# A change to a kernel

A Trainium2 kernel in raw Bass. Each change is traced through the code before it is run; then its result is given, and at the end why.

## The inputs

The reference program's inputs, by name, type and shape:

~~~text
x: float32 [4, 256, 256]
itok_BxS_13_99985: int32 [4, 256]
ctx_2048: float32 [4, 256, 256]
itok_BxS_0_1023: int32 [4, 256]
mask_BxSx4224_bf0: bool [4, 256, 528]
L0_ffn_gate_w: float32 [256, 768]
L0_ffn_up_w: float32 [256, 768]
L0_ffn_down_w: float32 [768, 256]
L0_ffn_gate_scale: float32 [768]
L0_ffn_up_scale: float32 [768]
L0_ffn_down_scale: float32 [256]
L1_ffn_w1: float32 [704, 256]
L1_ffn_w2: float32 [256, 704]
L1_ffn_w3: float32 [704, 256]
L2_xattn_wq: float32 [256, 256]
L2_xattn_wk: float32 [256, 256]
L2_xattn_wv: float32 [256, 256]
L2_xattn_wo: float32 [256, 256]
L2_ffn_gate_w: float32 [1024, 256]
L2_ffn_gate_b: float32 [1024]
L2_ffn_val_w: float32 [1024, 256]
L2_ffn_val_b: float32 [1024]
L2_ffn_out_w: float32 [256, 1024]
L2_ffn_out_b: float32 [256]
L3_xattn_W_kvc: float32 [256, 64]
L3_xattn_W_dq: float32 [256, 96]
L3_xattn_W_uq: float32 [96, 2048]
L3_xattn_W_qr: float32 [96, 1024]
L3_xattn_W_uk: float32 [64, 2048]
L3_xattn_W_kr: float32 [64, 64]
L3_xattn_W_uv: float32 [64, 2048]
L3_xattn_W_o: float32 [2048, 256]
L3_ffn_gate_w: float32 [256, 64]
L3_ffn_gate_proj_w: float32 [64, 256, 96]
L3_ffn_up_proj_w: float32 [64, 256, 96]
L3_ffn_down_proj_w: float32 [64, 96, 256]
~~~

## The kernel

This version passes the check below. Parts that the changes do not touch are left out, as marked.

~~~python
from contextlib import ExitStack
import numpy as np
import concourse.bass as bass
from concourse import mybir
F32 = mybir.dt.float32
F32R = mybir.dt.float32r
BF16 = mybir.dt.bfloat16
F16 = mybir.dt.float16
FP8 = mybir.dt.float8e4
I32 = mybir.dt.int32
U32 = mybir.dt.uint32
ALU = mybir.AluOpType
ACT = mybir.ActivationFunctionType
AX = mybir.AxisListType
P = 128
NT = 8
# ... lines 17 to 19 left out
HALF = 1536.0
MAGIC_HALF = MAGIC + 0x6600
FAR = -float(2.0 ** 100)
E7 = 64
CAP = 192
FIRST, LAST = 4, 62
ROW = D + 2 * E7
NONE = 8 * 1024
RSC = float(1.0 / np.sqrt(np.float32(32)))
SC4 = 1.0 / 16.0
SC6 = float(np.float32(1.0) / np.sqrt(np.float32(192)))
WN = (("w1", 1408, 704 * 256), ("w3", 1408, 704 * 256), ("w2", 1536, 704 * 256), ("g2", 2048, 1 << 18),
      ("v2", 2048, 1 << 18), ("o2", 2048, 1 << 18))
class Count:
    def __init__(self, sem, base):
        self.sem, self.base = sem, base
    def at(self, n):
        return self.sem, self.base + n
class Signals:
    def __init__(self, nc, ctx):
        self.nc, self.ctx = nc, ctx
        self.sems, self.value = {}, {}
    def __call__(self, name, n):
        if name not in self.sems:
            self.sems[name] = self.ctx.enter_context(self.nc.semaphore(name))
            self.value[name] = 0
        c = Count(self.sems[name], self.value[name])
        self.value[name] += n
        return c
class Mem:
    pass
class Room:
    def __init__(self, nc, at):
        self.nc, self.at = nc, at
    def __call__(self, name, shape, dt=F32):
        n = 1
        for d in shape[1:]:
            n *= d
        n *= {F32: 4, F32R: 4, I32: 4, U32: 4, BF16: 2, FP8: 1}[dt]
        t = self.nc.alloc_sbuf_tensor_at(name, shape, dt, offset=self.at)
        self.at += (n + 31) // 32 * 32
        assert self.at <= self.nc.sbuf_usable_end
        return t
def both(whole, low, a, e):
    whole.append(Room(a.nc, a.at)(f"w7f{e}", [P, 640]))
    low.append(a(f"w7l{e}", [P, 640], F32R))
NW, NX, NY = 12, 8, 4
def memory(nc, ctx, m):
    m.B = [ctx.enter_context(nc.psum_tensor(f"bank{i}", [P, 512], F32)) for i in range(8)]
    m.buf_in = nc.dram_tensor("slots_in", [E7 * CAP + 1024, ROW], F32, kind="Internal").ap()
    m.buf_out = nc.dram_tensor("rows_out", [NONE, D], F32, kind="Internal").ap()
    m.buf_bias = nc.dram_tensor("bias_parts", [3, 2048], BF16, kind="Internal").ap()
    a = Room(nc, (nc.sbuf_base + 31) // 32 * 32)
    m.X = a("X", [P, NT, D])
    hn = a.at
    m.HN = a("HN", [P, NT, D])
    m.ident, m.ones, m.before = [a(n, [P, P]) for n in ("ident", "ones", "before")]
    m.identb = a("identb", [P, P], BF16)
# ... lines 78 to 84 stand in the diff
    m.ids, m.seg = a("ids", [P, NT], I32), a("seg", [P, NT], I32)
    m.ge, m.em = a("ge", [P, 3, NT]), a("em", [P, 4, NT])
    m.HTh, m.HTl = [a("HT" + n, [P, 2, 1024], F32R) for n in "hl"]
    after_turned = a.at
    m.CTh, m.CTl = [a("CT" + n, [P, 4, 2, D], F32R) for n in "hl"]
    m.rsum = a("rsum", [P, 12])
    m.gw, m.rw = a("gw", [P, 6]), a("rw", [P, 6])
    m.bc = [a(f"bc{i}", [P, 2, 8]) for i in range(3)]
    m.bcp = a("bcp", [P, 3, 2, 8], BF16)
    ternary = a.at
    m.QW = {name: a("q_" + name, [P, cols], BF16) for name, cols, _ in WN}
    rest = a.at
    a = Room(nc, rest)
    m.CNh, m.CNl = [a("CN" + n, [P, NT, D], F32R) for n in "hl"]
    m.ax_at = (a.at, a.at + 8192)
    m.axh, m.axl = [a("x2" + n, [P, 4, 2 * D], F32R) for n in "hl"]
    second = a.at
    m.xraw = a("xraw", [P, 4, 2 * D])
    context = a.at
    m.CN = a("CN", [P, NT, D])
    m.CT = a("CT", [P, 4, 2, D])
    after_context = a.at
    m.w0 = a("w0", [P, 3, 1536], F32R)
    m.gs, m.us = a("gs", [P, 6]), a("us", [P, 6])
    m.dsb = a("dsb", [P, D])
    first = a.at
    a = Room(nc, first)
    m.w0raw = a("w0raw", [P, 3, 1536])
    m.w0q = a("w0q", [P, 3, 1536], FP8)
    m.sl = [a(f"sl{i}", [P, 512]) for i in range(2)]
    m.u0 = [a(f"u0{i}", [P, 2, 512]) for i in range(2)]
    m.u0h, m.u0l = [[a(f"u0{n}{i}", [P, 2, 512], F32R) for i in range(2)] for n in "hl"]
    a = Room(nc, first)
    m.sg0 = [a(f"sg{i}", [P, 512]) for i in range(2)]
    m.hf = [a(f"hf{i}", [P, 512]) for i in range(3)]
    m.hh, m.hl = [a("h" + n, [P, 9, 512], F32R) for n in "hl"]
    m.tmp = [a(f"tmp{i}", [P, D]) for i in range(2)]
    a = Room(nc, after_context)
    m.nm2 = [a(f"nm2{i}", [P, 2]) for i in range(6)]
    m.p2 = [a(f"p2{i}", [P, 2, 256]) for i in range(6)]
    m.hnsh, m.hnsl = [[a(f"hns{n}{i}", [P, D], F32R) for i in range(3)] for n in "hl"]
    over = Room(nc, context)
    m.pt2 = [over(f"pt2{i}", [P, 2, 256]) for i in range(4)] + [a(f"pt2{i}", [P, 2, 256]) for i in range(4, 8)]
    m.at2 = [a(f"at2{i}", [P, 256]) for i in range(2)]
    m.su2, m.ri2 = [[a(f"{n}2{i}", [P, 2, 4]) for i in range(2)] for n in ("su", "ri")]
    raws = a.at
    m.raw = [a(f"raw{i}", [P, 2048]) for i in range(3)]
    factors = second + 77952 + 4096 + 1024 + 512
    a = Room(nc, raws)
    m.f1 = ffn_memory(a, a, a, a, "l1f", 704, False)
    a = Room(nc, second)
    m.qth, m.qtl = [a("qt" + n, [P, 2, 1024], F32R) for n in "hl"]
    m.kth, m.ktl = [a("kt" + n, [P, 2, 1024], F32R) for n in "hl"]
    m.vnh, m.vnl = [a("vn" + n, [P, NT, D], F32R) for n in "hl"]
    m.p4 = [a(f"p4{i}", [P, 512]) for i in range(2)]
    m.pt4h, m.pt4l = [[a(f"pt4{n}{i}", [P, 4, 256], F32R) for i in range(2)] for n in "hl"]
    m.ot4h, m.ot4l = [[a(f"ot4{n}{i}", [P, 2, 256], F32R) for i in range(2)] for n in "hl"]
    m.nm4, m.bi4, m.su4, m.ri4 = [a(n, [P, NT]) for n in ("nm4", "bi4", "su4", "ri4")]
# ... lines 143 to 166 left out
    a.at = al.at
# ... lines 168 to 203 left out
    m.hT32 = Room(nc, hn)("hT32", [P, 2, 1024])
    m.row7 = a("row7", [P, NT, ROW])
    m.wt7 = m.row7[:, :, D:D + E7]
    m.rg = a("rg", [P, 2, 64])
    m.base7 = a("base7", [1, 128])
    m.lo7 = a("lo7", [P, NT, 64])
    m.mk7 = a("mk7", [P, NT * 64], BF16)
    m.oneb, m.beforeb = a("oneb", [P, P], BF16), a("beforeb", [P, P], BF16)
    m.sl7 = a("sl7", [P, NT, 64])
    m.m87, m.s87 = [a(n, [P, NT, 8]) for n in ("m87", "s87")]
    m.si7 = a("si7", [P, NT, 8], U32)
    m.ng7, m.sm7, m.r7 = [a(n, [P, NT]) for n in ("ng7", "sm7", "r7")]
    m.top7, m.fit7 = a("top7", [1, 1]), a("fit7", [1, 1], I32)
    assert a.at <= rest
    a = Room(nc, sixth)
    m.w7h.append(a("w7h3", [P, 640], F32R))
    both(m.w7f, m.w7l, a, 3)
    assert a.at <= seventh
    a = Room(nc, top)
    m.ex7, m.mr7 = a("ex7", [P, NT, 64]), a("mr7", [P, NT, 64])
    a = Room(nc, rest)
    for e in range(NW):
        m.w7h.append(a(f"w7h{FIRST + e}", [P, 640], F32R))
        both(m.w7f, m.w7l, a, FIRST + e)
    m.sg7 = [a(f"sg7{i}", [96, 512]) for i in range(3)]
    m.h7 = [a(f"h7{i}", [96, 512]) for i in range(3)]
    m.h7h, m.h7l = [[a(f"h7{n}{i}", [96, 512], F32R) for i in range(3)] for n in "hl"]
    assert a.at == rest + NW * 5120 + 12 * 2048
    m.xe7 = [a(f"xe7{i}", [96, 2, ROW]) for i in range(NX)]
    m.x7h, m.x7l = [[a(f"x7{n}{i}", [P, 2, CAP], F32R) for i in range(3)] for n in "hl"]
    m.ye7 = [a(f"ye7{i}", [96, 2, D]) for i in range(NY)]
    m.wv7 = a("wv7", [96, LAST - FIRST, 2])
    m.di7 = a("di7", [96, LAST - FIRST, 2], U32)
    assert a.at <= seventh
    a = Room(nc, rest)
    m.rw7 = [a(f"rw7{i}", [P, 8, D]) for i in range(6)]
    assert a.at <= rest + 10 * 5120
    a = Room(nc, rest + NW * 5120 + 18 * 2048)
    m.rw7 += [a(f"rw7{i}", [P, 8, D]) for i in range(6, NT)]
    assert a.at <= seventh
def ffn_memory(a, ax, ag, al, tag, hid, bias):
    f = Mem()
    nh, nk = hid // 2, (hid + 127) // 128
    f.mx, f.mc, f.rc, f.dg, f.du = [al(f"{tag}x{i}", [P, NT]) for i in range(5)]
    f.hmx, f.hmc, f.hrc, f.dh = [al(f"{tag}y{i}", [P, NT]) for i in range(4)]
    f.xf = [ax(f"{tag}xf{i}", [P, D]) for i in range(3)]
    f.xqt = [ax(f"{tag}xqt{i}", [P, 2, P], BF16) for i in range(2)]
    f.sg = [ag(f"{tag}sg{i}", [P, nh]) for i in range(2)]
    f.h = [a(f"{tag}h{i}", [P, hid]) for i in range(3)]
    f.hqt = [a(f"{tag}hqt{i}", [P, nk, P], BF16) for i in range(2)]
    if bias:
        f.r1, f.r2 = [al(f"{tag}r{i}", [P, NT]) for i in range(2)]
        f.r9 = al(f"{tag}r9", [P, NT, 9], BF16)
    return f
def mm3(T, out, lh, ll, rh, rl, first, last, **kw):
    T.matmul(out, lh, rh, start=first, stop=False, **kw)
    T.matmul(out, lh, rl, start=False, stop=False, **kw)
    return T.matmul(out, ll, rh, start=False, stop=last, **kw)
def low_half(a, n):
    return a.bitcast(BF16).rearrange("p (n two) -> p n two", two=2)[:, 0:n, 0]
class Norm:
    def __init__(self, nc, m, sig, turned=True, rows=None, width=1.0):
# ... lines 266 to 272 stand in the diff
        V, m = self.nc.vector, self.m
        V.wait_ge(*x)
        V.bn_stats(m.st[:, t, :], m.X[:, t, :]).then_inc(self.bn.sem, 1)
        V.wait_ge(*self.bn.at(t + 1))
        V.bn_aggr(m.mv[:, t, :], m.st[:, t, :]).then_inc(self.mv.sem, 1)
    def vector_var(self, g):
        V, m = self.nc.vector, self.m
        p = slice(2 * g, 2 * g + 2)
        V.wait_ge(*self.mv.at(2 * g + 2))
        V.tensor_scalar(m.ve[:, p], m.mv[:, p, 1], EPS, self.width, ALU.add, ALU.mult).then_inc(self.var.sem, 1)
    def gpsimd_rstd(self, g):
        G, m = self.nc.gpsimd, self.m
        p = slice(2 * g, 2 * g + 2)
        G.wait_ge(*self.var.at(g + 1))
        G.tensor_tensor(m.rs[:, p], m.ve[:, p], m.neghalf[:], ALU.pow).then_inc(self.rstd.sem, 1)
    def vector_apply(self, g):
        V, m = self.nc.vector, self.m
        V.wait_ge(*self.rstd.at(g + 1))
# ... lines 291 to 296 stand in the diff
        if g >= 2:
            T.wait_ge(*self.htl.at(g - 1))
        for c in range(2):
            for j in range(2):
                i = T.transpose(m.B[g % 2][:, c * 256 + j * 128:c * 256 + j * 128 + 128],
                                m.HN[:, 2 * g + j, c * 128:c * 128 + 128], m.ident[:])
        i.then_inc(self.tr.sem, 1)
    def scalar_high(self, g):
        A, m = self.nc.scalar, self.m
        A.wait_ge(*self.tr.at(g + 1))
        A.copy(m.HTh[:, :, 256 * g:256 * g + 256],
               m.B[g % 2][:].rearrange("p (c n) -> p c n", c=2)).then_inc(self.hth.sem, 1)
    def vector_low(self, g):
        V, m = self.nc.vector, self.m
        w = slice(256 * g, 256 * g + 256)
        V.wait_ge(*self.hth.at(g + 1))
        V.tensor_tensor(m.HTl[:, :, w], m.B[g % 2][:].rearrange("p (c n) -> p c n", c=2),
                        m.HTh[:, :, w].bitcast(F32), ALU.subtract).then_inc(self.htl.sem, 1)
    def vector(self, missing, x):
        for g in range(6):
            if g < 4:
                for t in (2 * g, 2 * g + 1):
                    if t >= missing:
                        self.vector_stats(t, x(t))
                self.vector_var(g)
            if 1 <= g < 5:
                self.vector_apply(g - 1)
            if g >= 2:
                self.vector_low(g - 2)
    def vector_rest(self, x):
        self.vector_stats(7, x(7))
        self.vector_var(3)
        self.vector_low(2)
        self.vector_apply(3)
    def gpsimd(self):
        for g in range(4):
            self.gpsimd_rstd(g)
    def tensor(self):
        for g in range(4):
            self.tensor_turn(g)
    def scalar(self):
        for g in range(4):
            self.scalar_high(g)
def begin(nc, io, m, sig):
    m.const = sig("consts", 10)
    m.ld_x = [sig(f"load{g}", 16) for g in range(4)]
    m.ld_ctxT, m.ld_ids, m.ld_ctx, m.ld_seg = [sig(f"load{i}", 16) for i in range(4, 8)]
    m.ld_w0 = [sig(f"load{k}", 16) for k in range(8, 11)]
    m.ld_scale = sig("load11", 48)
    m.zeroed = sig("slots_zeroed", 16 * 8)
    def sync():
        S = nc.sync
        for g in range(4):
            S.dma_start(m.X[:, 2 * g:2 * g + 2, :], io["x"][:, 2 * g:2 * g + 2, :]).then_inc(m.ld_x[g].sem, 16)
        S.dma_start(m.CT[:], io["ctxT"]).then_inc(m.ld_ctxT.sem, 16)
        S.dma_start(m.ids[:], io["ids"]).then_inc(m.ld_ids.sem, 16)
        S.dma_start(m.CN[:], io["ctx"]).then_inc(m.ld_ctx.sem, 16)
        S.dma_start(m.seg[:], io["seg"]).then_inc(m.ld_seg.sem, 16)
# ... lines 355 to 365 left out
        G, c = nc.gpsimd, m.const
        G.memset(m.ident[:], 0.0).then_inc(c.sem, 1)
        G.wait_ge(*c.at(1))
        G.affine_select(out=m.ident[:], in_=m.ident[:], compare_op=ALU.not_equal, fill=1.0, base=0,
                        pattern=[[-1, P]], channel_multiplier=1).then_inc(c.sem, 1)
# ... lines 371 to 377 left out
        G.affine_select(out=m.before[:], in_=m.ones[:], compare_op=ALU.is_ge, fill=0.0, base=-1,
                        pattern=[[1, P]], channel_multiplier=-1).then_inc(c.sem, 1)
# ... lines 380 to 382 left out
def l0x(nc, io, m, sig):
    T, V, A, G, B = nc.tensor, nc.vector, nc.scalar, nc.gpsimd, m.B
    norm = m.norm = Norm(nc, m, sig)
    x = m.x = sig("x", 32)
    done = m.xfinal = lambda t: x.at(16 * (t // 4) + 12 + t % 4 + 1)
    nxt = m.next_norm = Norm(nc, m, sig)
# ... lines 389 to 441 left out
    def vector_masks():
        V.wait_ge(*m.ld_ids.at(16))
        V.tensor_copy(m.idf[:], m.ids[:]).then_inc(em.sem, 1)
        V.wait_ge(*em.at(1))
        for k in range(3):
            V.tensor_scalar(m.ge[:, k, :], m.idf[:], 3125.0 * (k + 1), None, ALU.is_ge).then_inc(em.sem, 1)
        V.wait_ge(*em.at(4))
        V.tensor_scalar(m.em[:, 0, :], m.ge[:, 0, :], -1.0, 1.0, ALU.mult, ALU.add).then_inc(em.sem, 1)
# ... lines 450 to 452 left out
    def vector_add(k):
# ... lines 454 to 456 left out
        for j in range(2):
            b = (0, 1, 6, 7)[(2 * k + j) % 4]
            V.wait_ge(*down.at(2 * k + j + 1))
            for i2 in range(2):
# ... lines 461 to 463 left out
                V.scalar_tensor_tensor(m.X[:, t, :], B[b][:, i2 * 256:i2 * 256 + 256], m.em[:, e, t:t + 1],
                                       m.X[:, t, :], ALU.mult, ALU.add).then_inc(x.sem, 1)
    def vector():
# ... lines 467 to 471 left out
        for k in range(9):
            if k == 5:
                for t in range(4):
                    nxt.vector_stats(t, done(t))
            if k < 8:
                for f in range(2):
                    V.wait_ge(*gate.at(2 * k + f + 1))
                    V.tensor_tensor(m.u0[k % 2][:, f, :], B[bank(k, f)][:], m.sl[f][:],
                                    ALU.mult).then_inc(hid.sem, 1)
# ... lines 481 to 493 left out
def l0f(nc, io, m, sig):
    T, V, A, G, B = nc.tensor, nc.vector, nc.scalar, nc.gpsimd, m.B
    norm, prev = m.next_norm, m.xfinal
# ... lines 497 to 499 left out
    m.next_norm = Norm(nc, m, sig, False, width=32.0)
# ... lines 501 to 556 left out
    def vector_add(n):
        for j in range(2):
            b = 6 + j
            V.wait_ge(*down.at(2 * n + j + 1))
            for i2 in range(2):
# ... lines 562 to 564 left out
                V.tensor_tensor(m.tmp[i2][:], B[b][:, i2 * 256:i2 * 256 + 256], m.dsb[:],
                                ALU.mult).then_inc(scaled.sem, 1)
                V.wait_ge(*scaled.at(t + 1))
                V.tensor_tensor(m.X[:, t, :], m.X[:, t, :], m.tmp[i2][:], ALU.add).then_inc(x.sem, 1)
    def vector():
        norm.vector(4, prev)
        V.wait_ge(*m.ld_scale.at(48))
        for k in range(14):
            if k < 12:
# ... lines 574 to 576 left out
                V.scalar_tensor_tensor(m.hf[k % 3][:], B[3 + 2 * (k % 2)][:], m.us[:, k % 6:k % 6 + 1],
                                       m.sg0[k % 2][:], ALU.mult, ALU.mult).then_inc(hid.sem, 1)
# ... lines 579 to 591 left out
def l1x(nc, io, m, sig):
    T, V, A, G, S, B = nc.tensor, nc.vector, nc.scalar, nc.gpsimd, nc.sync, m.B
    norm, prev = m.next_norm, m.xfinal
    x = m.x = sig("x", NT)
    done = m.xfinal = lambda t: x.at(t + 1)
    nxt = m.next_norm = Norm(nc, m, sig, False)
# ... lines 598 to 648 left out
    def vector_mean(k):
        V.wait_ge(*wsum.at(k + 1))
        V.tensor_scalar(m.gw[:, k:k + 1], B[7][:, 0:1], 1.0 / WN[k][2], EPS, ALU.mult,
# ... lines 652 to 654 left out
    def gpsimd_ternary(k, part):
        name, cols, _ = WN[k]
        r = m.raw[k % 3][:, 0:cols]
        if part == 0:
            G.wait_ge(*wrec.at(k + 1))
            G.tensor_scalar(r, r, m.rw[:, k:k + 1], MAGIC, ALU.mult, ALU.add).then_inc(wround.sem, 1)
            G.wait_ge(*wround.at(2 * k + 1))
            G.tensor_scalar(r, r, MAGIC + 1.0, MAGIC - 1.0, ALU.min, ALU.max).then_inc(wround.sem, 1)
        else:
            G.wait_ge(*wround.at(2 * k + 2))
            G.tensor_scalar(m.QW[name][:], r, -MAGIC, 1.0, ALU.add, ALU.mult).then_inc(m.wq.sem, 1)
# ... lines 666 to 728 left out
    def scalar():
        ffn = m.ahead[704]
        for k in range(20):
# ... lines 732 to 745 left out
            for t in split_tiles(k):
                A.wait_ge(*norm.hn.at(t + 1))
# ... lines 748 to 763 left out
    def vector():
# ... lines 765 to 768 left out
        norm.vector_apply(0)
# ... lines 770 to 773 left out
        for k in range(20):
            if k < 16:
                for odd in range(2):
                    V.wait_ge(*sc.at(2 * k + odd + 1))
                    V.tensor_reduce(m.nm2[2 * (k % 3) + odd][:], B[2 * (k % 2) + odd][:].rearrange(
                        "p (m n) -> p m n", m=2), AX.X, ALU.max, negate=True).then_inc(nm.sem, 1)
# ... lines 780 to 785 left out
                V.wait_ge(*ex.at(4 * t + 4))
                V.reciprocal(m.ri2[t % 2][:], m.su2[t % 2][:]).then_inc(ri.sem, 1)
            if k >= 5 and k % 2:
                t = k // 2 - 2
                if t >= 2:
                    V.wait_ge(*x.at(t - 1))
                V.wait_ge(*rb.at(t + 1))
                V.tensor_tensor(m.at2[t % 2][:], B[6][:, 0:256], m.rb2[t % 2][:], ALU.mult).then_inc(att.sem, 1)
            if k >= 6 and k % 2 == 0:
                nxt.vector_stats(k // 2 - 3, done(k // 2 - 3))
            if k in (9, 13, 17):
                nxt.vector_var((k - 9) // 4)
            if k in (15, 17, 19):
                g = (k - 15) // 2
                V.wait_ge(*hsl.at(2 * g + 2))
                nxt.vector_apply(g)
                if g == 0:
                    V.wait_ge(*m.wq.at(6))
                if g < 2:
                    ffn.vector_max_x(2 * g)
            if 1 <= k < 4:
                norm.vector_apply(k)
    def gpsimd_bias():
        for z in (m.b9, *m.f2.xr):
            G.memset(z[:], 0.0).then_inc(bzero.sem, 1)
        G.wait_ge(*m.biasld.at(48))
        for i in range(2):
            G.tensor_scalar(m.bc[0][:, i, :], m.bc[0][:, i, :], m.rw[:, 3 + i:4 + i], 1.0, ALU.mult,
                            ALU.mult).then_inc(bsplit.sem, 1)
        G.wait_ge(*bsplit.at(2))
        for i in range(3):
            G.tensor_copy(m.bcp[:, i], m.bc[i][:]).then_inc(bsplit.sem, 1)
            if i < 2:
                G.wait_ge(*bsplit.at(2 * i + 3))
                G.tensor_tensor(m.bc[i + 1][:], m.bc[i][:], m.bcp[:, i], ALU.subtract).then_inc(bsplit.sem, 1)
                G.wait_ge(*bsplit.at(2 * i + 4))
    def gpsimd():
        norm.gpsimd()
        for k in range(20):
            for t in split_tiles(k):
                G.wait_ge(*hsh.at(t + 1))
                G.tensor_tensor(m.hnsl[t % 3][:], m.HN[:, t, :], m.hnsh[t % 3][:].bitcast(F32),
                                ALU.subtract).then_inc(hsl.sem, 1)
            if k >= 5 and k % 2:
                t = k // 2 - 2
                G.wait_ge(*att.at(t + 1))
                G.tensor_tensor(m.X[:, t, :], m.at2[t % 2][:], m.X[:, t, :], ALU.add).then_inc(x.sem, 1)
            if 3 <= k < 15:
                gpsimd_ternary((k - 3) // 2, (k - 3) % 2)
            if k in (9, 13, 17):
                nxt.gpsimd_rstd((k - 9) // 4)
            if k in (16, 18):
                m.ahead[704].gpsimd_scales(k - 16)
        m.gpsimd_bias = gpsimd_bias
    return {"tensor": tensor, "scalar": scalar, "vector": vector, "gpsimd": gpsimd, "sync": sync}
def bitffn(nc, io, m, sig, f, hid, names, kidx, missing, bias, beside):
    T, V, A, G, S, B = nc.tensor, nc.vector, nc.scalar, nc.gpsimd, nc.sync, m.B
    nh, nk = hid // 2, (hid + 127) // 128
    norm, prev = m.next_norm, m.xfinal
    x = m.x_of[hid] = sig("x", NT)
    done = m.xfinal = lambda t: x.at(t + 1)
    nxt = m.next_norm = Norm(nc, m, sig)
    wg = m.QW[names[0]][:].rearrange("p (c m) -> p c m", c=2)
    wu = m.QW[names[1]][:].rearrange("p (c m) -> p c m", c=2)
    wd = m.QW[names[2]][:].rearrange("p (c m) -> p c m", m=D)
    mx, mc, rc, dg, du = [sig(n, 4) for n in ("x_max", "x_clip", "x_recip", "x_gate_scale", "x_up_scale")]
    xq, xt, xqt, dm = [sig(n, NT) for n in ("x_quant", "x_quant_T", "x_quant_T_sbuf", "down")]
    hmx, hmc, hrc, dh, hq, ht, hqt = [sig(n, NT) for n in (
        "h_max", "h_clip", "h_recip", "h_scale", "h_quant", "h_quant_T", "h_quant_T_sbuf")]
    up, gate, hd = [sig(n, 2 * NT) for n in ("up", "gate", "hid_p" if bias else "hid")]
    if bias:
        parts9, xr, xb = sig("x_recip_parts", 20), sig("x_recip_T", NT), sig("x_biased", NT)
    ahead = m.ahead[hid] = Mem()
    def sync():
        S.wait_ge(*prev(NT - 1))
        beside["sync"]()
    def tensor_up(t, halves=(0, 1)):
        T.wait_ge(*xqt.at(t + 1))
        if t == 0:
            T.wait_ge(*m.wq.at(6))
        if bias:
            T.wait_ge(*xr.at(t + 1))
        for c2 in halves:
            bg, bu = 2 + 2 * c2, 3 + 2 * c2
            w = slice(c2 * nh, c2 * nh + nh)
            if t:
                T.wait_ge(*hd.at(2 * (t - 1) + c2 + 1))
            for i, (bank, wt) in enumerate(((bg, wg), (bu, wu))):
                T.matmul(B[bank][:, 0:nh], f.xqt[t % 2][:, 0, :], wt[:, 0, w], start=True, stop=False)
                r = T.matmul(B[bank][:, 0:nh], f.xqt[t % 2][:, 1, :], wt[:, 1, w], start=False, stop=not bias)
                if bias:
                    r = T.matmul(B[bank][:, 0:nh], f.xr[t % 2][:], m.b9[:, i * hid + w.start:i * hid + w.stop],
                                 start=False, stop=True)
            r.then_inc(up.sem, 1)
    def tensor_turn_x(t):
        T.wait_ge(*xq.at(t + 1))
        if t:
            T.wait_ge(*xqt.at(t))
        pb = B[0][:].bitcast(BF16)
        if bias:
            T.wait_ge(*parts9.at(t // 2 * 5 + 5))
            if t == 0:
                T.wait_ge(*m.biasrows.at(48))
            if t:
                T.wait_ge(*xr.at(t))
            T.transpose(pb[0:9, 256:384], f.r9[:, t, :], m.identb[:])
        xl = low_half(f.xf[t % 3][:], D)
        for c in range(2):
            i = T.transpose(pb[:, c * 128:c * 128 + 128], xl[:, c * 128:c * 128 + 128], m.identb[:])
        i.then_inc(xt.sem, 1)
    def tensor_turn_h(t):
        T.wait_ge(*hq.at(t + 1))
        if t:
            T.wait_ge(*hqt.at(t))
        pb, hl = B[6][:].bitcast(BF16), low_half(f.h[t % 3][:], hid)
        for c in range(nk):
            k = min(128, hid - 128 * c)
            i = T.transpose(pb[0:k, c * 128:c * 128 + 128], hl[:, c * 128:c * 128 + k], m.identb[:])
        i.then_inc(ht.sem, 1)
    def tensor_down(t):
        T.wait_ge(*hqt.at(t + 1))
        if t == 0 and bias:
# ... lines 908 to 914 left out
    def tensor():
        for k in range(3, NT + 5):
# ... lines 917 to 926 left out
            if k in (9, 11):
                if bias and k == 11:
                    T.wait_ge(*m.rows_done.at(1))
                nxt.tensor_turn((k - 9) // 2)
# ... lines 931 to 961 left out
    def scalar():
        for k in range(3, NT + 5):
# ... lines 964 to 969 left out
            if k < NT + 1:
                scalar_turned_x(k - 1)
            if k < NT:
                scalar_round_x(k)
            if 4 <= k < NT + 4:
                scalar_turned_h(k - 4)
            if k in (9, 11):
                nxt.scalar_high((k - 9) // 2)
    def vector_max_h(t):
        w = slice(t, t + 1)
        V.wait_ge(*hd.at(2 * t + 2))
        V.tensor_reduce(f.hmx[:, w], f.h[t % 3][:], AX.X, ALU.max, apply_absolute_value=True).then_inc(hmx.sem, 1)
        V.wait_ge(*hmx.at(t + 1))
        V.tensor_scalar(f.hmc[:, w], f.hmx[:, w], EPS, 1.0 / 127.0, ALU.max, ALU.mult).then_inc(hmc.sem, 1)
        V.wait_ge(*hmc.at(t + 1))
        V.reciprocal(f.hrc[:, w], f.hmc[:, w]).then_inc(hrc.sem, 1)
    def vector_up(t):
        if t % 2 == 0:
            V.wait_ge(*du.at(t // 2 + 1))
        if t >= 3:
            V.wait_ge(*ht.at(t - 2))
        for c2 in range(2):
            w = slice(c2 * nh, c2 * nh + nh)
            V.wait_ge(*gate.at(2 * t + c2 + 1))
            V.scalar_tensor_tensor(f.h[t % 3][:, w], B[3 + 2 * c2][:, 0:nh], f.du[:, t:t + 1], f.sg[c2][:], ALU.mult,
                                   ALU.mult).then_inc(hd.sem, 1)
    def vector_max_x(t):
        w, p = slice(t, t + 2), t // 2
        V.wait_ge(*norm.hn.at(t + 2))
        V.tensor_reduce(f.mx[:, w], m.HN[:, w, :], AX.X, ALU.max, apply_absolute_value=True).then_inc(mx.sem, 1)
        V.wait_ge(*mx.at(p + 1))
        V.tensor_scalar(f.mc[:, w], f.mx[:, w], EPS, 1.0 / 127.0, ALU.max, ALU.mult).then_inc(mc.sem, 1)
        V.wait_ge(*mc.at(p + 1))
        V.reciprocal(f.rc[:, w], f.mc[:, w]).then_inc(rc.sem, 1)
    def vector_add(t):
        V.wait_ge(*dm.at(t + 1))
        V.wait_ge(*dh.at(t + 1))
        if bias:
            V.wait_ge(*xb.at(t + 1))
        V.scalar_tensor_tensor(m.X[:, t, :], B[7][:, 0:D], f.dh[:, t:t + 1], m.X[:, t, :], ALU.mult,
                               ALU.add).then_inc(x.sem, 1)
    def vector():
        for t in range(missing, NT):
            norm.vector_stats(t, prev(t))
        norm.vector_var(3)
        vector_up(0)
        for k in range(3, NT + 5):
            if "vector" in beside:
                beside["vector"](k)
            if k < NT + 3:
                vector_max_h(k - 3)
            if k == 4:
                norm.vector_apply(3)
            if k < NT and k % 2 == 0:
                vector_max_x(k)
            if k >= 6:
                nxt.vector_stats(k - 6, done(k - 6))
            if k in (7, 9, 11):
# ... lines 1028 to 1035 stand in the diff
                vector_add(k - 5)
    def gpsimd_scales(t):
        w, p = slice(t, t + 2), t // 2
        G.wait_ge(*mc.at(p + 1))
        if t == 0:
            G.wait_ge(*m.wq.at(6))
        G.tensor_scalar(f.dg[:, w], f.mc[:, w], m.gw[:, kidx[0]:kidx[0] + 1], 1.0, ALU.mult, ALU.mult).then_inc(dg.sem, 1)
        G.tensor_scalar(f.du[:, w], f.mc[:, w], m.gw[:, kidx[1]:kidx[1] + 1], 1.0, ALU.mult, ALU.mult).then_inc(du.sem, 1)
        if bias:
            G.wait_ge(*rc.at(p + 1))
            for i, r in enumerate((f.rc, f.r1, f.r2)):
                G.tensor_copy(f.r9[:, w, 3 * i:3 * i + 3], r[:, w].unsqueeze(2).to_broadcast([P, 2, 3])).then_inc(
                    parts9.sem, 1)
                if i < 2:
                    G.wait_ge(*parts9.at(5 * p + 2 * i + 1))
                    G.tensor_tensor((f.r1, f.r2)[i][:, w], r[:, w], f.r9[:, w, 3 * i], ALU.subtract).then_inc(
                        parts9.sem, 1)
                    G.wait_ge(*parts9.at(5 * p + 2 * i + 2))
    def gpsimd_scale_h(t):
        w = slice(t, t + 1)
        G.wait_ge(*hmc.at(t + 1))
        G.tensor_scalar(f.dh[:, w], f.hmc[:, w], m.gw[:, kidx[2]:kidx[2] + 1], 1.0, ALU.mult, ALU.mult).then_inc(dh.sem, 1)
    def gpsimd_bias(t):
        G.tensor_tensor(m.X[:, t, :], m.X[:, t, :], m.bb[:], ALU.add).then_inc(xb.sem, 1)
    def gpsimd():
        norm.gpsimd_rstd(3)
        if bias:
            G.wait_ge(*m.biasld.at(48))
        for k in range(3, NT + 5):
            if k < NT and k % 2 == 0:
                gpsimd_scales(k)
            if k < NT + 3:
                gpsimd_scale_h(k - 3)
            if bias and k < NT + 3:
# ... lines 1070 to 1075 stand in the diff
    ahead.vector_max_x, ahead.gpsimd_scales = vector_max_x, gpsimd_scales
    parts = {"tensor": tensor, "scalar": scalar, "vector": vector, "gpsimd": gpsimd}
    if bias:
        parts["sync"] = sync
    return parts
def l2x(nc, io, m, sig):
    T, V, A, G, S, B = nc.tensor, nc.vector, nc.scalar, nc.gpsimd, nc.sync, m.B
    norm, prev = m.next_norm, m.xfinal
    x = m.x = sig("x", NT)
    done = m.xfinal = lambda t: x.at(t + 1)
    nxt = m.next_norm = Norm(nc, m, sig, False)
    pj, pjh, pjl = sig("qkv", 12), sig("qkv_hi", 12), sig("qkv_lo", 12)
    sc, nm, bi, ex, ri, tr = [sig(n, NT) for n in ("scores", "neg_max", "exp_bias", "exps", "recip", "probs_T")]
    pth, ptl = sig("probs_T_hi", NT), sig("probs_T_lo", NT)
    pv, oh, ol, y = [sig(n, 4) for n in ("heads", "heads_hi", "heads_lo", "heads_out")]
    def wx(a, i, c):
        return a[:, i, c * D:c * D + D]
    def tensor_project():
        i = 0
        for n in range(2):
            w = slice(n * 512, n * 512 + 512)
            T.wait_ge(*norm.htl.at(2 * n + 2))
            for part in range(2):
                for e in range(2):
                    if i == 2:
                        norm.tensor_turn(3)
                    b = 2 + i % 4
                    if i >= 4:
                        T.wait_ge(*pjl.at(i - 3))
                    for c in range(2):
                        r = mm3(T, B[b][:], wx(m.axh, part, c)[:, e * 128:e * 128 + 128],
                                wx(m.axl, part, c)[:, e * 128:e * 128 + 128], m.HTh[:, c, w], m.HTl[:, c, w],
                                c == 0, c == 1)
                    r.then_inc(pj.sem, 1)
                    i += 1
            for g in (2 * n, 2 * n + 1):
                b = 2 + i % 4
                if i >= 4:
                    T.wait_ge(*pjl.at(i - 3))
                for j in range(2):
                    t = 2 * g + j
                    for c in range(2):
                        r = mm3(T, B[b][:, j * 256:j * 256 + 256], m.HTh[:, c, t * 128:t * 128 + 128],
                                m.HTl[:, c, t * 128:t * 128 + 128], wx(m.axh, 2, c), wx(m.axl, 2, c), c == 0, c == 1)
                r.then_inc(pj.sem, 1)
                i += 1
    def projected():
        i = 0
        for n in range(2):
            w = slice(n * 512, n * 512 + 512)
            for dh, dl in ((m.qth, m.qtl), (m.kth, m.ktl)):
                for e in range(2):
                    yield i, B[2 + i % 4][:], dh[:, e, w], dl[:, e, w]
                    i += 1
            for g in (2 * n, 2 * n + 1):
                p = slice(2 * g, 2 * g + 2)
                yield i, B[2 + i % 4][:].rearrange("p (m n) -> p m n", m=2), m.vnh[:, p, :], m.vnl[:, p, :]
                i += 1
# ... lines 1134 to 1230 left out
    def vector():
# ... lines 1232 to 1238 left out
        for k in range(NT + 3):
            if k >= 5 and k % 2 == 1:
                for t in (k - 5, k - 4):
                    nxt.vector_stats(t, done(t))
                nxt.vector_var((k - 5) // 2)
            if k < NT:
                V.wait_ge(*sc.at(k + 1))
                V.tensor_reduce(m.nm4[:, k:k + 1], B[k % 2][:], AX.X, ALU.max, negate=True).then_inc(nm.sem, 1)
                V.wait_ge(*nm.at(k + 1))
                V.tensor_scalar(m.bi4[:, k:k + 1], m.nm4[:, k:k + 1], SC4, None, ALU.mult).then_inc(bi.sem, 1)
# ... lines 1249 to 1257 left out
            if k in (6, 8, 10):
                nxt.vector_apply(k // 2 - 3)
            if k in (7, 8):
                ffn.vector_max_x(2 * (k - 7))
            if k >= 3 and (k - 3) % 2 == 1:
# ... lines 1263 to 1268 left out
                for j in range(2):
                    t = 2 * g + j
                    V.scalar_tensor_tensor(m.X[:, t, :], B[6 + g % 2][:, j * 256:j * 256 + 256], m.ri4[:, t:t + 1],
                                           m.X[:, t, :], ALU.mult, ALU.add).then_inc(x.sem, 1)
    def gpsimd():
# ... lines 1274 to 1276 left out
        nxt.gpsimd_rstd(0)
        ffn.gpsimd_scales(0)
        nxt.gpsimd_rstd(1)
        ffn.gpsimd_scales(2)
        nxt.gpsimd_rstd(2)
    return {"tensor": tensor, "scalar": scalar, "vector": vector, "gpsimd": gpsimd}
def l2w(nc, io, m, sig):
    A, G = nc.scalar, nc.gpsimd
# ... lines 1285 to 1297 left out
def keys(nc, io, m, sig):
    T, V, A, G, S, B = nc.tensor, nc.vector, nc.scalar, nc.gpsimd, nc.sync, m.B
# ... lines 1300 to 1302 left out
    rope, turned, added, roph = [sig(n, c) for n, c in (
        ("rope_keys", 4), ("rope_turned", 4), ("rope_added", 2), ("rope_hi", 4))]
    m.keys_done = sig("keys", 4)
    unit, rows, m.rows_done = sig("ident_fp32r", 1), sig("value_rows", 1), sig("value_rows_sbuf", 1)
# ... lines 1307 to 1332 left out
    def tensor(k):
# ... lines 1334 to 1340 left out
        if 5 <= k < 9:
# ... lines 1342 to 1345 left out
            else:
                T.wait_ge(*turned.at(k - 5))
            mm3(T, B[1][:], m.krh[:, j, :], m.krl[:, j, :], m.KBh[low, half(n)], m.KBl[low, half(n)],
                True, True).then_inc(rope.sem, 1)
        if k == 9:
            T.wait_ge(*unit.at(1))
            T.wait_ge(*turned.at(4))
# ... lines 1353 to 1356 left out
            i.then_inc(rows.sem, 1)
    def scalar(k):
# ... lines 1359 to 1361 left out
        if 11 <= k < 13:
            for t in range(4 * k - 44, 4 * k - 40):
                A.activation(m.nm6[:, t, :], m.iota[:], ACT.Square,
                             bias=m.segf[:, t:t + 1]).then_inc(square.sem, 1)
# ... lines 1366 to 1374 left out
    def vector(k):
        if k == 3:
            V.wait_ge(*m.ld_seg.at(16))
            V.tensor_copy(m.segf[:], m.seg[:]).then_inc(seg.sem, 1)
            V.wait_ge(*seg.at(1))
            V.tensor_scalar(m.segf[:], m.segf[:], -1.0, 4.0, ALU.mult, ALU.add).then_inc(seg.sem, 1)
# ... lines 1381 to 1384 left out
        if 6 <= k < 10:
# ... lines 1386 to 1389 left out
            V.tensor_tensor(m.tk[2 * n + j][:].rearrange("p (a n) -> p a n", a=2),
                            B[1][:].rearrange("p (a n) -> p a n", a=2), (cosk2, sint2)[j], ALU.mult).then_inc(turned.sem, 1)
        if k == 10:
            V.wait_ge(*rows.at(1))
# ... lines 1394 to 1400 left out
    def vector_window():
        V.wait_ge(*square.at(8))
        V.tensor_scalar(m.nm6[:], m.nm6[:], 20.0, FAR, ALU.is_gt, ALU.mult).then_inc(m.window.sem, 1)
    m.vector_window = vector_window
    def gpsimd(k):
        if k == 4:
            G.tensor_copy(m.identr[:], m.ident[0:64, 0:64]).then_inc(unit.sem, 1)
        if k in (7, 9):
            n = (k - 7) // 2
            G.wait_ge(*turned.at(2 * n + 2))
            G.tensor_tensor(m.tk[2 * n][:], m.tk[2 * n][:], m.tk[2 * n + 1][:], ALU.add).then_inc(added.sem, 1)
    return {"tensor": tensor, "scalar": scalar, "vector": vector, "gpsimd": gpsimd, "sync": sync}
def l3p(nc, io, m, sig):
    T, V, A, G, B = nc.tensor, nc.vector, nc.scalar, nc.gpsimd, m.B
    norm, prev = m.next_norm, m.xfinal
# ... lines 1416 to 1509 left out
def l3x(nc, io, m, sig):
    T, V, A, G, B = nc.tensor, nc.vector, nc.scalar, nc.gpsimd, m.B
# ... lines 1512 to 1514 left out
    m.next_norm = Norm(nc, m, sig, rows=m.row7[:, :, 0:D])
# ... lines 1516 to 1664 left out
    def vector():
        V.wait_ge(*m.window.at(1))
        for k in range(74):
# ... lines 1668 to 1682 left out
            if 3 <= k < 67:
# ... lines 1684 to 1686 left out
                for s in range(2):
                    v = V.tensor_tensor_reduce(
                        out=m.sc6[k2 % 3][:, s, :], in0=B[2 + k2 % 2][:, s * 256:s * 256 + 256],
                        in1=m.nm6[:, 2 * g + k2 % 2, :], scale=-SC6, scalar=3.0e38, op0=ALU.add, op1=ALU.min,
                        accum_out=m.mn6[k2 % 5][:, s:s + 1])
                v.then_inc(mn.sem, 1)
            if k < 64 and k % 2 == 0:
                q, j = k // 2, k // 2 % 2
                V.wait_ge(*qp.at(q + 1))
                V.tensor_tensor(m.qs[j][:], B[1][:, 0:256], m.sint[:], ALU.mult).then_inc(qs.sem, 1)
                V.tensor_tensor(m.qf[j][:], B[0][:].rearrange("p (s n) -> p s n", s=2), m.cosa[:],
                                ALU.mult).then_inc(qf.sem, 1)
                V.wait_ge(*qf.at(q + 1))
                for s in range(2):
                    half = slice(64 * s, 64 * s + 64)
                    v = V.tensor_tensor(m.qf[j][half, s, :], m.qf[j][half, s, :], m.qs[j][half, :], ALU.add)
# ... lines 1703 to 1707 left out
            if k >= 26:
# ... lines 1709 to 1711 left out
                if ago == 2:
                    r.norm.vector_apply(g)
# ... lines 1714 to 1719 left out
            if k >= 10 and k % 2 and (k - 10) // 2 % 8 == 7:
                g = (k - 10) // 16
                V.wait_ge(*y.at(8 * g + 8))
                for q in range(2):
                    t = 2 * g + q
                    V.tensor_tensor(m.X[:, t, :], B[7][:, q * 256:q * 256 + 256], m.X[:, t, :],
                                    ALU.add).then_inc(x.sem, 1)
    def gpsimd():
        r.gpsimd_small()
        for k in range(74):
            if 4 <= k < 68:
                j = (k - 4) % 5
                G.wait_ge(*ri.at(k - 3))
                for s in range(2):
                    i = G.tensor_scalar(m.p6[j][:, s, :], m.p6[j][:, s, :], m.ri6[j][:, s:s + 1], 1.0, ALU.mult,
                                        ALU.mult)
# ... lines 1736 to 1747 left out
class Weights:
    def __init__(self, nc, io, m, sig):
        self.nc, self.io, self.m = nc, io, m
        self.ld = [sig(f"load{s}", 16 * (E7 // 8)) for s in range(8)]
        self.hi = sig("w7_hi", E7)
        self.lo_v, self.lo_g = sig("w7_lo_v", E7 - FIRST), sig("w7_lo_g", FIRST)
# ... lines 1754 to 1778 left out
        G = self.nc.gpsimd
# ... lines 1780 to 1782 left out
class Router:
    def __init__(self, nc, io, m, sig):
        self.nc, self.io, self.m = nc, io, m
        self.norm = m.next_norm
        self.rld, self.bld = sig("load10", 16), sig("load11", 16)
        self.small, self.ht32, self.lg, self.lo, self.m8, self.mr, self.mk = [sig(n, c) for n, c in (
            ("ones_bf16", 2), ("normed_T_f32", 4), ("logits", 4), ("logits_sbuf", 4), ("top8", 8), ("replaced", 8),
            ("chosen", 4))]
        self.cnt, self.sl, self.s8, self.si = [sig(n, c) for n, c in (
            ("counts", 4), ("slots", 4), ("slots8", 8), ("slot_ids", 4))]
        self.total, self.top, m.fit = sig("totals", 1), sig("largest", 1), sig("fit", 1)
        m.scattered = sig("scattered", 16 * 64)
        self.ng, self.ex, self.wt = sig("neg_top", 4), sig("exps_router", 8), sig("router_weights", 20)
        self.places = sig("places", 8)
# ... lines 1797 to 1801 left out
        G, m = self.nc.gpsimd, self.m
# ... lines 1803 to 1808 left out
    def tensor_turn(self, g, bank):
        T, m = self.nc.tensor, self.m
        T.wait_ge(*self.norm.hn.at(2 * g + 2))
# ... lines 1812 to 1843 left out
    def vector_mask(self, g, bank):
# ... lines 1845 to 1856 left out
        V.tensor_scalar(m.ng7[:, p], m.m87[:, p, 0], -1.0, None, ALU.mult).then_inc(self.ng.sem, 1)
    def vector_places(self, g):
        V, m = self.nc.vector, self.m
        V.wait_ge(*self.mk.at(g + 1))
        for t in (2 * g, 2 * g + 1):
            V.tensor_tensor_scan(m.row7[:, t, D + E7:ROW], m.ones[:, 0:E7], m.mk7[:, t * 64:t * 64 + 64],
                                 m.place[:, t:t + 1], ALU.mult, ALU.add).then_inc(self.places.sem, 1)
# ... lines 1864 to 1883 left out
    def vector_slots(self, g, bank):
        V, m, p = self.nc.vector, self.m, slice(2 * g, 2 * g + 2)
        V.wait_ge(*self.cnt.at(g + 1))
        V.tensor_tensor(m.sl7[:, p, :].rearrange("p m n -> p (m n)"), bank[:, 0:128],
                        m.mk7[:, 128 * g:128 * g + 128], ALU.mult).then_inc(self.sl.sem, 1)
# ... lines 1889 to 1892 left out
        V.tensor_scalar(m.si7[:, p, :], m.s87[:, p, :], -1.0, None, ALU.add).then_inc(self.si.sem, 1)
    def gpsimd_scatter(self, g, i):
        G, m = self.nc.gpsimd, self.m
# ... lines 1896 to 1902 left out
        G.indirect_dma_start(out=m.buf_in, out_offset=bass.IndirectOffsetOnAxis(ap=m.si7[:, t, j:j + 1], axis=0),
                             in_=m.row7[:, t, :], in_offset=None).then_inc(m.scattered.sem, 16)
# ... lines 1905 to 1909 left out
    def vector_weights(self, g):
        V, m, p = self.nc.vector, self.m, slice(2 * g, 2 * g + 2)
        V.wait_ge(*self.ex.at(2 * g + 2))
        V.tensor_tensor(m.wt7[:, p, :], m.ex7[:, p, :],
                        m.mk7[:, 128 * g:128 * g + 128].rearrange("p (m n) -> p m n", m=2),
                        ALU.mult).then_inc(self.wt.sem, 1)
        V.wait_ge(*self.wt.at(5 * g + 1))
        V.reduce_sum(m.sm7[:, p], m.wt7[:, p, :], AX.X).then_inc(self.wt.sem, 1)
# ... lines 1918 to 1920 left out
        for t in (2 * g, 2 * g + 1):
            V.tensor_scalar(m.wt7[:, t, :], m.wt7[:, t, :], m.r7[:, t:t + 1], None, ALU.mult).then_inc(self.wt.sem, 1)
    def vector_fit(self, bank):
        V, m = self.nc.vector, self.m
        V.wait_ge(*self.total.at(1))
        V.reduce_max(m.top7[:], bank[0:1, 0:64], AX.X).then_inc(self.top.sem, 1)
        V.wait_ge(*self.top.at(1))
        V.tensor_scalar(m.fit7[:], m.top7[:], float(CAP), None, ALU.is_le).then_inc(m.fit.sem, 1)
class Dense:
    def __init__(self, nc, m, sig, runs, others=0):
        self.nc, self.m = nc, m
        self.up, self.gate, self.hid, self.hidh, self.hidl = [sig(n, runs + others) for n in (
            "up", "gate", "hid", "hid_hi", "hid_lo")]
        self.down = sig("down", 2 * runs + others)
# ... lines 1935 to 1938 left out
    def tensor_up(self, i, e, n, part, at=None):
# ... lines 1940 to 1956 left out
    def vector(self, i, at):
        V, m, n = self.nc.vector, self.m, i % 2
        V.wait_ge(*self.gate.at(at + 1))
        V.tensor_tensor(m.h7[n][:], m.B[self.up_banks(i)[1]][0:96, :], m.sg7[n][:], ALU.mult).then_inc(self.hid.sem, 1)
# ... lines 1961 to 1974 left out
    def vector_add(self, i, e, n, downs, x, before):
        V, m = self.nc.vector, self.m
        for j in range(2):
            V.wait_ge(*self.down.at(downs + j + 1))
            for i2 in range(2):
# ... lines 1980 to 1982 left out
                V.scalar_tensor_tensor(m.X[:, t, :], m.B[self.down_bank(i, j)][:, i2 * 256:i2 * 256 + 256],
                                       m.wt7[:, t, e:e + 1], m.X[:, t, :], ALU.mult, ALU.add).then_inc(x.sem, 1)
def head(nc, io, m, sig):
    T, V, A, G, S, B = nc.tensor, nc.vector, nc.scalar, nc.gpsimd, nc.sync, m.B
    r, w7, prev, norm = m.router, m.weights, m.xfinal, m.next_norm
# ... lines 1988 to 2036 left out
    def vector():
        r.vector_stats(3, prev)
        r.norm.vector_apply(3)
# ... lines 2040 to 2067 left out
def few(nc, io, m, sig):
    T, V, A, G, S, B = nc.tensor, nc.vector, nc.scalar, nc.gpsimd, nc.sync, m.B
# ... lines 2070 to 2086 left out
    def rows(buf, e):
# ... lines 2088 to 2091 left out
    def sync():
        S.wait_ge(*m.scattered.at(16 * 64))
        for k in range(ns + 2):
            if k < ns:
# ... lines 2096 to 2098 left out
                S.dma_start(m.xe7[k % NX][:], rows(m.buf_in, FIRST + k)).then_inc(xld[k % NX].sem, 16)
# ... lines 2100 to 2108 left out
        for t in range(NT):
            S.wait_ge(*(xs.at(rank(t) + 1) if t in by_tensor else x.at(4 * nl + rank(t) + 1)))
            S.dma_start(io["out"][:, t, :], m.X[:, t, :]).then_inc(out.sem, 16)
# ... lines 2112 to 2167 left out
    def tensor_sum(t):
# ... lines 2169 to 2174 left out
        T.matmul(B[6][:, 0:D], m.ident[:], m.X[:, t, :], start=False, stop=True).then_inc(summed.sem, 1)
# ... lines 2176 to 2195 left out
    def scalar():
# ... lines 2197 to 2210 left out
        for t in by_tensor:
            A.wait_ge(*summed.at(rank(t) + 1))
            A.copy(m.X[:, t, :], B[6][:, 0:D]).then_inc(xs.sem, 1)
# ... lines 2214 to 2226 left out
    def vector_gated(s):
        n, w = part(s)
        V.wait_ge(*gate.at(s + 1))
        V.tensor_tensor(m.h7[n][:, w], B[2 + s % 2][0:96, CAP:2 * CAP], m.sg7[s % 3][:, 0:CAP],
                        ALU.mult).then_inc(hid.sem, 1)
    def vector_sum(t):
        r, n = m.rw7[t], 3 * rank(t)
        V.wait_ge(*rld[t].at(16))
        V.tensor_tensor(r[:, 0:4, :], r[:, 0:4, :], r[:, 4:8, :], ALU.add).then_inc(red.sem, 1)
        V.wait_ge(*red.at(n + 1))
        V.tensor_tensor(r[:, 0:2, :], r[:, 0:2, :], r[:, 2:4, :], ALU.add).then_inc(red.sem, 1)
        V.wait_ge(*red.at(n + 2))
        V.tensor_tensor(r[:, 0, :], r[:, 0, :], r[:, 1, :], ALU.add).then_inc(red.sem, 1)
    def vector():
# ... lines 2241 to 2259 left out
        for t in range(NT):
# ... lines 2261 to 2265 left out
            V.tensor_tensor(m.X[:, t, :], m.X[:, t, :], m.rw7[t][:, 0, :], ALU.add).then_inc(x.sem, 1)
# ... lines 2267 to 2276 left out
def every(nc, io, m, sig):
    T, V, A, G, S = nc.tensor, nc.vector, nc.scalar, nc.gpsimd, nc.sync
# ... lines 2279 to 2282 left out
    def sync():
# ... lines 2284 to 2287 left out
        for t in range(NT):
            S.wait_ge(*x.at(4 * (runs - 2 + t // 4) + t % 4 + 1))
            S.dma_start(io["out"][:, t, :], m.X[:, t, :]).then_inc(out.sem, 16)
# ... lines 2291 to 2321 left out
    m, sig = Mem(), Signals(nc, ctx)
# ... lines 2323 to 2340 left out
    sig.value = {name: value.get(name, 0) for name in sig.sems}
# ... lines 2342 to 2355 left out
def layouts(i):
    a = {k: np.asarray(v) for k, v in i.items()}
    def rows(m, n=None):
# ... lines 2359 to 2367 left out
    z["w0"] = np.stack([rows(a["L0_ffn_gate_w"]), rows(a["L0_ffn_up_w"]), rows(a["L0_ffn_down_w"])], 1)
# ... lines 2369 to 2371 left out
    z["w1"] = rows(a["L1_ffn_w1"].T)
    z["w3"] = rows(a["L1_ffn_w3"].T)
    z["w2"] = rows(np.concatenate([a["L1_ffn_w2"].T, np.zeros((64, D), np.float32)], 0))
    z["w4"] = np.stack([rows(a["L2_xattn_" + n].T) for n in ("wq", "wk", "wv", "wo")], 1)
    z["g2"] = rows(a["L2_ffn_gate_w"].T)
    z["v2"] = rows(a["L2_ffn_val_w"].T)
    z["o2"] = rows(a["L2_ffn_out_w"].T)
# ... lines 2379 to 2400 left out
def kernel(**inputs):
# ... lines 2402 to 2405 left out
    for name, v in layouts(inputs).items():
        arrays[f"in_{name}"] = v
        io[name] = nc.dram_tensor(f"in_{name}", v.shape, mybir.dt.from_np(v.dtype), kind="ExternalInput").ap()
    io["out"] = nc.dram_tensor("out_0", (P, NT, D), F32, kind="ExternalOutput").ap()
# ... lines 2410 to 2413 left out
~~~

## The check

Each version is built for the chip and then run in the instruction-level simulator with its race detector on. The run must end, and the outputs must be finite and agree with the reference within bounds. A version can fail by a data race, a semaphore race, a deadlock, NaN or inf, wrong values, a read of memory that it has not written, or a refusal by the build. The simulator fills memory that was never written with NaN and refuses most reads of bytes that still belong to an earlier tile.

## Change 1, to the kernel above

~~~diff
--- before.py
+++ after.py
@@ -78,7 +78,7 @@
     m.neghalf = a("neghalf", [P, 2])
     m.st = a("st", [P, NT, 6])
     m.mv = a("mv", [P, NT, 2])
-    m.ve, m.rs, m.idf, m.segf = [a(n, [P, NT]) for n in ("ve", "rs", "idf", "segf")]
+    m.ve, m.rs, m.sh, m.idf, m.segf = [a(n, [P, NT]) for n in ("ve", "rs", "sh", "idf", "segf")]
     m.zt = a("zt", [P, ROW])
     m.place = a("place", [P, NT])
     m.placei = a("placei", [P, NT], I32)
@@ -266,7 +266,7 @@
         self.nc, self.m, self.width = nc, m, width
         self.rows = m.HN if rows is None else rows
         self.bn, self.mv, self.hn = sig("bn", NT), sig("meanvar", NT), sig("normed", NT)
-        self.var, self.rstd = sig("var", 4), sig("rstd", 4)
+        self.var, self.rstd, self.shift = sig("var", 4), sig("rstd", 4), sig("shift", NT)
         if turned:
             self.tr, self.hth, self.htl = sig("normed_T", 4), sig("normed_T_hi", 4), sig("normed_T_lo", 4)
     def vector_stats(self, t, x):
@@ -291,6 +291,16 @@
         for t in (2 * g, 2 * g + 1):
             V.tensor_scalar(self.rows[:, t, :], m.X[:, t, :], m.mv[:, t, 0:1], m.rs[:, t:t + 1],
                             ALU.subtract, ALU.mult).then_inc(self.hn.sem, 1)
+    def gpsimd_apply(self, g):
+        G, m = self.nc.gpsimd, self.m
+        for t in (2 * g, 2 * g + 1):
+            G.wait_ge(*self.rstd.at(g + 1))
+            G.tensor_scalar(m.sh[:, t:t + 1], m.mv[:, t, 0:1], m.rs[:, t:t + 1], -1.0, ALU.mult,
+                            ALU.mult).then_inc(self.shift.sem, 1)
+        for t in (2 * g, 2 * g + 1):
+            G.wait_ge(*self.shift.at(t + 1))
+            G.tensor_scalar(self.rows[:, t, :], m.X[:, t, :], m.rs[:, t:t + 1], m.sh[:, t:t + 1], ALU.mult,
+                            ALU.add).then_inc(self.hn.sem, 1)
     def tensor_turn(self, g):
         T, m = self.nc.tensor, self.m
         T.wait_ge(*self.hn.at(2 * g + 2))
@@ -1028,8 +1038,6 @@
                 nxt.vector_var((k - 7) // 2)
             if k in (10, 12):
                 nxt.vector_low((k - 10) // 2)
-            if k in (8, 10, 12):
-                nxt.vector_apply((k - 8) // 2)
             if k < NT + 2:
                 vector_up(k - 2)
             if k >= 5:
@@ -1070,6 +1078,7 @@
                 gpsimd_bias(k - 3)
             if k in (7, 9, 11):
                 nxt.gpsimd_rstd((k - 7) // 2)
+                nxt.gpsimd_apply((k - 7) // 2)
             beside["gpsimd"](k)
     ahead.tensor_turn_x, ahead.tensor_up = tensor_turn_x, tensor_up
     ahead.scalar_round_x, ahead.scalar_turned_x, ahead.scalar_gate = scalar_round_x, scalar_turned_x, scalar_gate
~~~

### Trace

1. The diff, hunk by hunk.
- `memory`: a new SBUF tile `m.sh`, `[P, NT]` F32, sits between `rs` and `idf`, 32 bytes per partition. Every later tile moves up by 32.
- `Norm.__init__`: a new count `self.shift = sig("shift", NT)` in every Norm.
- `Norm.gpsimd_apply(g)`: a new method. It makes two `[P,1]` products into `m.sh` that increment `shift`, then two `[P,D]` tensor_scalars into `self.rows` that increment `hn`.
- `bitffn.vector`: `nxt.vector_apply` at k = 8, 10, 12 goes, and with it the waits on `rstd.at(1..3)` on the Vector queue.
- `bitffn.gpsimd`: `nxt.gpsimd_apply(0..2)` is issued at k = 7, 9, 11, right after `nxt.gpsimd_rstd`.

2. Tile `m.sh`. `NT` is 8, so it takes 8 * 4 = 32 bytes, which is already a multiple of 32. The address `rest` moves with it, and the layout assertions such as `assert a.at == rest + NW * 5120 + 12 * 2048` are relative to `rest`. The definitions of `seventh` and `top` are left out, so the total cannot be formed, and the growth is small. The columns `m.sh[:, t:t+1]` are written by the first loop of `gpsimd_apply` and read only by the second, under the same name. There is no unwritten read here.

3. Operands. `G.tensor_scalar(m.sh[:, t:t + 1], m.mv[:, t, 0:1], m.rs[:, t:t + 1], -1.0, ALU.mult, ALU.mult)` uses SBUF only, with a pointer scalar and an immediate. The second form uses two `[P,1]` pointers, both F32. GpSimd must not touch PSUM, and none of `m.X`, `m.HN`, `m.rs`, `m.sh` lies there. Existing calls such as `G.tensor_scalar(f.dg[:, w], f.mc[:, w], m.gw[:, ...], 1.0, ...)` have the pointer-and-immediate shape. The Trainium skill does not say anything against two pointers on GpSimd.
The algebra is x * rs + (-(mean * rs)), which equals (x - mean) * rs up to rounding.

4. Can the first loop start? For g = 0, `G.wait_ge(*self.rstd.at(1))` follows `nxt.gpsimd_rstd(0)` on the same queue. That instruction waits on `self.var.at(1)`, which the Vector queue raises at k = 7 in `nxt.vector_var(0)`. Before that, `nxt.vector_stats(0, done(0))` runs at k = 6 and `vector_stats(1, done(1))` at k = 7, the latter placed ahead of `vector_var`. Tiles 0 and 1 of X come from `vector_add(0)` at k = 5 and `vector_add(1)` at k = 6. No cycle is visible, so `rstd` reaches its value. `mv` is complete before `var`, so its read is ordered too. The two small products for t = 0 and t = 1 are issued, and each adds 1 to `shift`.

5. Second loop, g = 0, t = 0: `G.wait_ge(*self.shift.at(t + 1))`. What number does this wait for? `Count.at` returns `self.sem, self.base + n`. The base comes from `Signals.__call__`: `c = Count(self.sems[name], self.value[name])`, then `self.value[name] += n`. All Norms share one hardware semaphore named "shift", and each construction raises the next base by NT = 8, whether or not anything increments the semaphore.

6. Norms built before the one in question:
- `l0x`: `norm = m.norm = Norm(nc, m, sig)`, base 0.
- `l0x`: `nxt = m.next_norm = Norm(nc, m, sig)`, base 8.
- `l0f`: `m.next_norm = Norm(nc, m, sig, False, width=32.0)`, base 16.
- `l1x`: `nxt = m.next_norm = Norm(nc, m, sig, False)`, base 24.
- `bitffn` with 704: `nxt = m.next_norm = Norm(nc, m, sig)`, base 32.

The build order is fixed by the hand-over, because each stage takes `m.next_norm` from the one before. Could another order give base 0? `m.norm` of `l0x` needs no predecessor and `bitffn` reads `m.next_norm`, so at least the two Norms of `l0x` exist and the base is 8 or more in any case.

7. Who increments "shift"? The only `.then_inc(self.shift.sem, 1)` in the printed text is in `gpsimd_apply`, and its only caller is `bitffn.gpsimd`. The Norms of `l0x`, `l0f` and `l1x` use `vector_apply`, which raises only `hn`. Their 32 reserved counts on "shift" never arrive. When GpSimd reaches the wait for t = 0, the semaphore stands at 2 and the wait asks for 32 + 0 + 1 = 33. For contrast, `bn`, `meanvar`, `normed`, `var` and `rstd` receive their full count from every Norm, so their bases stay true.

8. Could a later increment meet it? The next increments of `shift` would be in `gpsimd_apply(1)`, on the same queue behind the blocked wait. The left-out line before `sig.value = {name: value.get(name, 0) for name in sig.sems}` is not seen. The printed one resets Python-side bases at the end, after the stages have already formed their counts. Nothing on the page lowers the base of 32 or adds 32 to the semaphore, so GpSimd stops at 33.

9. What then stops? `hn` for the nxt norm of the first BitFFN never advances. TensorE waits at `nxt.tensor_turn(0)`, k = 9, on `self.hn.at(2)`. GpSimd also owes `gpsimd_scale_h(t)` for k = 8 onward, so `dh` stalls at 5 (k = 3..7). Vector's `vector_add(5)` at k = 10 waits on `dh.at(6)`. Every engine runs dry.

10. The remaining places, briefly. `hn` now takes increments 1 to 6 from GpSimd and 7 and 8, by the usual `vector_apply(3)`, from Vector. The Vector pair waits for `rstd.at(4)`, and `norm.gpsimd_rstd(3)` sits behind `gpsimd_apply(2)` on the in-order GpSimd queue, so the two sources would stay apart. The previous Norm's last `hn` increments come from Vector at k = 4, ahead of its `var` increment at k = 7, which GpSimd awaits.
As to data, `self.rows` is `m.HN`. The last HN readers of the 704 stage are the quantising reads of tiles 0 and 1, well before X tile 0 is final, since `x` depends on `down`, which depends on those values. A rewrite at k = 7 therefore follows them.
The cross-core warning for GpSimd does not bite either: `sh` is written and read per partition, and a wait stands between.

11. Weighing. The operands are legal and the order around `hn` and HN holds. The wait of step 7 cannot be met on any schedule, and no race is visible ahead of it. The forecast is a hang: GpSimd waits for "shift" to reach 33 while it stands at 2, in the first BitFFN at k = 7.

Verdict before the run: it deadlocks (chance of passing: 3 in 100).

### Result

The version deadlocked.

~~~text
DeadlockException: Deadlock detected!
simulate(): machine quiescent with 38 timeline(s) still parked — deadlock:
  core 0 I-2665: parked on SemWait { wait: SyncWait { sync_type: semaphore, id: 116, ant_name: Some("normed"), wait_mode: sem_ge_imm, wait_value: Some(34), wait_reg: None }, receive_overhead_ns: 29 }
  core 0 I-450: parked on SemWait { wait: SyncWait { sync_type: semaphore, id: 156, ant_name: Some("bias_split"), wait_mode: sem_ge_imm, wait_value: Some(7), wait_reg: None }, receive_overhead_ns: 0 }
  core 0 I-5949: parked on SemWait { wait: SyncWait { sync_type: semaphore, id: 120, ant_name: Some("normed_T"), wait_mode: sem_ge_imm, wait_value: Some(9), wait_reg: None }, receive_overhead_ns: 8 }
[cut]
~~~

## Trying a fix

Step 7 found it. The cut message shows only dependents: "normed" 34 is 32 + 2 and "normed_T" 9 is 8 + 1. Ahead of a later reservation, only increments made may be reserved: six per `bitffn` Norm. Reserving NT there would make the second stage wait for 9 at 8.

~~~diff
--- before.py
+++ after.py
@@ -267,5 +267,5 @@
         self.rows = m.HN if rows is None else rows
         self.bn, self.mv, self.hn = sig("bn", NT), sig("meanvar", NT), sig("normed", NT)
-        self.var, self.rstd, self.shift = sig("var", 4), sig("rstd", 4), sig("shift", NT)
+        self.var, self.rstd = sig("var", 4), sig("rstd", 4)
         if turned:
             self.tr, self.hth, self.htl = sig("normed_T", 4), sig("normed_T_hi", 4), sig("normed_T_lo", 4)
@@ -856,4 +856,5 @@
     done = m.xfinal = lambda t: x.at(t + 1)
     nxt = m.next_norm = Norm(nc, m, sig)
+    nxt.shift = sig("shift", 6)
     wg = m.QW[names[0]][:].rearrange("p (c m) -> p c m", c=2)
     wu = m.QW[names[1]][:].rearrange("p (c m) -> p c m", c=2)
~~~

The first BitFFN now waits for "shift" 1 to 6 and the second for 7 to 12, exactly what `gpsimd_apply(0..2)` supplies. No semaphore or byte is added. What remains is what the hang hid: the changed rounding of the normed rows, and "normed" increments from two engines, likely ordered through `rstd.at(4)` although that caller is left out. Neither looks serious, so a pass is favoured. Chance of passing: 83 in 100.

The patched version passed the check.

The run confirms that reserving six counts in each `bitffn` and none in other Norms lets every wait on "shift" be met; the patched version was not run on a chip. It cures the fault and gives up nothing: GpSimd keeps the three applies. A count passed to the `Norm` constructor would serve as well. The pass also shows the new rounding within bounds, though the link through the left-out `rstd.at(4)` caller remains unprinted.

## Why change 1 failed

The rule comes from `Signals.__call__`: the base of a later count is the sum of all counts reserved before it under the same name, so a reservation that a later one follows must equal the increments delivered. Before the change, all Norms used the same methods for `hn` and `rstd`, and those totals matched. A chip would hang on the failing version too, because no increment can meet the wait (not run).

The trace in hindsight. Steps 5 to 7 decided it, and their numbers recount correctly. Step 9 is false in part: "Vector's `vector_add(5)` at k = 10 waits on `dh.at(6)`". Vector does not get there, because `nxt.vector_low(0)` is issued earlier in the same trip and waits on `hth`, which needs the blocked turn. The cause stands without it. Step 10 is too broad where it calls the quantising reads of tiles 0 and 1 the last HN readers of the stage: `vector_max_x(6)` at k = 6 reads tiles 6 and 7. What the rewrite needs is that each tile's own readers come before its X is final, for tiles 0 to 5. Step 8 left open what the lines before the `sig.value` reset do; the result settles that doubt. Step 10's ordering of HN and of the two sources of `hn` is supported by the pass of the patched version, in the simulator only. The trace named no second fault, though it missed that each `bitffn` delivers 6 of its reserved 8.

To carry over. When a change adds a count to a constructor shared by many stages, and bases accumulate by name, so that later waits build on them, compare the number reserved with the increments each instance really makes, including instances that never call the new method and ones that call it for fewer groups.
